# A change to a kernel

A Trainium2 kernel in Tile for eight cores. Each change is traced through the code before it is run; then its result is given, and at the end why.

## The inputs

From the reference program:

~~~python
kernel_name = 'mk_adj_preln_d2_adj_512_f85b59'
def setup_float32(seed: int = 0):
    np.random.seed(seed)
    _w = jnp.asarray
    def _rec_inputs():
        import jax
        import jax.numpy as jnp
        _gk = jax.random.key(0)
        x = -0.0003929 + 0.9999 * jax.random.normal(jax.random.fold_in(_gk, 1), (128, 128, 512), jnp.float32)
        _w = (1.0 + jnp.arange(128, dtype=jnp.float32)) ** -0.5
        _w = _w / _w.mean()
        _pij = jnp.clip(0.0625 * _w[:, None] * _w[None, :], 0.0, 1.0)
        _a = jax.random.uniform(jax.random.fold_in(_gk, 2), (128, 128)) < _pij
        _a = jnp.logical_or(_a, jnp.swapaxes(_a, -1, -2))
        _a = jnp.logical_or(_a, jnp.eye(128, dtype=bool))
        _af = _a.astype(jnp.float32)
        _af = _af * jax.random.uniform(jax.random.fold_in(_gk, 3), (128, 128), jnp.float32, 0.05, 1)
        adj = _af
        return x, adj
    x, adj = _rec_inputs()
    def _L0_gnn_setup():
        import jax, jax.numpy as jnp
        import numpy as np
        B, N, F_IN, F_OUT = (16, 2048, 512, 512)
        key = jax.random.key(0)
        k1, k2, k3 = jax.random.split(key, 3)
        x = jax.random.normal(k1, (B, N, F_IN), dtype=jnp.float32)
        adj = jax.random.uniform(k2, (N, N), dtype=jnp.float32)
        bound = np.sqrt(6.0 / F_OUT)
        weight = jax.random.uniform(k3, (F_IN, F_OUT), dtype=jnp.float32, minval=-bound, maxval=bound)
        bias = jnp.zeros((F_OUT,), dtype=jnp.float32)
        return {'x': x, 'adj': adj, 'weight': weight, 'bias': bias}
    _L0_gnn_all = _L0_gnn_setup()
    _L0_gnn_in = {k: v for k, v in _L0_gnn_all.items() if k in ('weight', 'bias', )}
    del _L0_gnn_all
    def _L1_gnn_setup():
        import jax, jax.numpy as jnp
        import numpy as np
        B, N, D, H = (4, 2048, 512, 8)
        HD = D // H
        key = jax.random.key(0)
        ks = jax.random.split(key, 10)
        x = jax.random.normal(ks[0], (B, N, D), dtype=jnp.float32)
        adj = (jax.random.uniform(ks[1], (N, N)) < 0.1).astype(jnp.float32)
        s = 1.0 / np.sqrt(D)
        Wq = jax.random.normal(ks[2], (D, D), dtype=jnp.float32) * s
        Wk = jax.random.normal(ks[3], (D, D), dtype=jnp.float32) * s
        Wv = jax.random.normal(ks[4], (D, D), dtype=jnp.float32) * s
        Wo = jax.random.normal(ks[5], (D, D), dtype=jnp.float32) * s
        bq = jnp.zeros((D,), jnp.float32)
        bk = jnp.zeros((D,), jnp.float32)
        bv = jnp.zeros((D,), jnp.float32)
        bo = jnp.zeros((D,), jnp.float32)
        return {'x': x, 'adj': adj, 'Wq': Wq, 'bq': bq, 'Wk': Wk, 'bk': bk, 'Wv': Wv, 'bv': bv, 'Wo': Wo, 'bo': bo}
    _L1_gnn_all = _L1_gnn_setup()
    _L1_gnn_in = {k: v for k, v in _L1_gnn_all.items() if k in ('Wq', 'bq', 'Wk', 'bk', 'Wv', 'bv', 'Wo', 'bo', )}
    del _L1_gnn_all
    return {
        "x": x,
        "adj": adj,
        "L0_gnn_weight": _L0_gnn_in["weight"],
        "L0_gnn_bias": _L0_gnn_in["bias"],
        "L1_gnn_Wq": _L1_gnn_in["Wq"],
        "L1_gnn_bq": _L1_gnn_in["bq"],
        "L1_gnn_Wk": _L1_gnn_in["Wk"],
        "L1_gnn_bk": _L1_gnn_in["bk"],
        "L1_gnn_Wv": _L1_gnn_in["Wv"],
        "L1_gnn_bv": _L1_gnn_in["bv"],
        "L1_gnn_Wo": _L1_gnn_in["Wo"],
        "L1_gnn_bo": _L1_gnn_in["bo"],
    }
def setup_inputs():
    return {k: jnp.asarray(v).astype(jnp.bfloat16) for k, v in setup_float32(0).items()}
~~~

## The kernel

This version passes the check below.

~~~python
import heapq
from concourse import mybir
from concourse.libnrt import (
    PhysicalAddress,
    get_dma_mask_from_physical,
    logical_to_physical_core_id,
)
from concourse.masks import make_identity
F32 = mybir.dt.float32
BF16 = mybir.dt.bfloat16
ALU = mybir.AluOpType
ACTF = mybir.ActivationFunctionType
POOL = mybir.EngineType.Pool
ENGINES = {
    mybir.EngineType.PE, mybir.EngineType.DVE, mybir.EngineType.Activation, POOL,
}
NC = 8
B, N, D, H, HD = 128, 128, 512, 8, 64
NB = B // NC
C = D // 128
EPS = 1e-5
GROUPS = (2,) * 8
NV = 8
ND = 6
BUFS = dict(tr=2, o=1, x1c=8)
X = dict(
    x=[2.9, 5.0] + [7.5] * 2 + [10.5] * 4 + [14.0] * 4 + [16.0] * 4,
    at=4.7, b0=3.0, w0=4.8, wq=6.8, wk=9.0, wv=10.5, wo=13.0,
)
PE_, DVE_, ACT_, PL_ = "PE", "DVE", "ACT", "PL"
LAT_X = 0.22
LAT_SELF = {PE_: 0.0, DVE_: 0.13, ACT_: 0.13, PL_: 0.10}
class Plan:
    def __init__(self, bufs):
        self.bufs = bufs
        self.ops = {}
        self.users = {}
    def op(self, key, engines, deps=(), alloc=(), use=(), ready=0.0, due=None):
        self.ops[key] = dict(
            eng=engines, deps=list(deps), alloc=list(alloc), use=list(use) + list(alloc),
            ready=ready, due=due,
        )
        for u in self.ops[key]["use"]:
            self.users.setdefault(u, set()).add(key)
    def run(self):
        ops = self.ops
        succ = {k: [] for k in ops}
        for k, o in ops.items():
            for d in o["deps"]:
                succ[d].append(k)
        due = {}
        def get_due(k):
            st = [k]
            while st:
                k = st[-1]
                if k in due:
                    st.pop()
                    continue
                todo = [s for s in succ[k] if s not in due]
                if todo:
                    st.extend(todo)
                    continue
                o = ops[k]
                v = o["due"] if o["due"] is not None else 1e9
                for s in succ[k]:
                    v = min(v, due[s] - LAT_X)
                due[k] = v - min(o["eng"].values())
                st.pop()
        for k in ops:
            get_due(k)
        engs = [PE_, ACT_, DVE_, PL_]
        free_at = dict.fromkeys(engs, 0.0)
        end, where = {}, {}
        left = {u: set(s) for u, s in self.users.items()}
        freed = {}
        rot = {t: [] for t in self.bufs}
        pend = {e: [] for e in engs}
        for k in sorted(ops, key=lambda k: due[k]):
            for e in ops[k]["eng"]:
                pend[e].append(k)
        out = []
        t = 0.0
        n = len(ops)
        events = [0.0]
        seen = {0.0}
        def push(x):
            x = round(x, 4)
            if x not in seen:
                seen.add(x)
                heapq.heappush(events, x)
        for o in ops.values():
            if o["ready"]:
                push(o["ready"])
        while len(out) < n:
            if not events:
                stuck = [k for k in sorted(ops, key=lambda k: due[k]) if k not in where][:12]
                raise RuntimeError(f"plan is stuck at {t}: {stuck}")
            t = heapq.heappop(events)
            for e in engs:
                if free_at[e] > t + 1e-9:
                    continue
                for k in pend[e]:
                    o = ops[k]
                    if o["ready"] > t + 1e-9:
                        continue
                    ok = True
                    for d in o["deps"]:
                        if d not in end:
                            ok = False
                            break
                        lat = LAT_SELF[e] if where[d] == e else LAT_X
                        if end[d] + lat > t + 1e-6:
                            push(end[d] + lat)
                            ok = False
                            break
                    if not ok:
                        continue
                    for tag, inst in o["alloc"]:
                        r = rot[tag]
                        i = len(r) - self.bufs[tag]
                        if i >= 0:
                            f = freed.get((tag, r[i]))
                            if f is None or f + LAT_X > t + 1e-6:
                                if f is not None:
                                    push(f + LAT_X)
                                ok = False
                                break
                    if not ok:
                        continue
                    for tag, inst in o["alloc"]:
                        rot[tag].append(inst)
                    d = o["eng"][e]
                    where[k] = e
                    end[k] = t + d
                    free_at[e] = t + d
                    push(t + d)
                    for u in o["use"]:
                        left[u].discard(k)
                        freed_t = max(t + d, freed.get(("x",) + u, 0))
                        freed[("x",) + u] = freed_t
                        if not left[u]:
                            freed[u] = freed_t
                    out.append((t, len(out), e, k))
                    for ee in o["eng"]:
                        pend[ee].remove(k)
                    break
        self.end, self.where, self.due = end, where, due
        self.span = max(end.values())
        return [(e, k, t) for t, _, e, k in sorted(out)]
def build(GROUPS, P=7.4, BUFS=None, X=None, flex=True):
    bufs = dict(mm=3, tr=1, s0=1, s1=1, o=2, h1=2, ar=2, xb=2, ahT=2, x1=4, h2=2, x1c=11,
                h2T=2, qT=2, kT=2, t=8, pr=4, pT=4, on=2, oT=2, y=4)
    bufs.update(BUFS or {})
    for i in range(8):
        bufs[f"vt{i}"] = 1
    p = Plan(bufs)
    NB = sum(GROUPS)
    where, first = {}, []
    for k, n in enumerate(GROUPS):
        first.append(len(where))
        for bb in range(n):
            where[len(where)] = (k, bb)
    C, H = 4, 8
    xarr = X["x"]
    def evac(a, d):
        return {ACT_: a, DVE_: d} if flex else {ACT_: a}
    p.op(("at",), {DVE_: 0.3}, ready=X["at"])
    p.op(("cbc",), {PE_: 1.3}, ready=X["wo"], alloc=[("mm", "cbc")])
    p.op(("cbce",), {ACT_: 0.48}, deps=[("cbc",)], use=[("mm", "cbc")])
    for j in range(NB):
        k, bb = where[j]
        f, n = first[k], GROUPS[k]
        p.op(("bs1", j), {DVE_: 0.6}, ready=xarr[j])
        p.op(("ba1", j), {DVE_: 0.07}, deps=[("bs1", j)])
        p.op(("h1", j), {DVE_: 0.26}, deps=[("ba1", j)], alloc=[("h1", j)])
        p.op(("rs1", j), {PL_: 0.78}, deps=[("ba1", j)])
        p.op(("ar", j), {PL_: 0.34}, deps=[("rs1", j), ("at",)], alloc=[("ar", j)])
        p.op(("xb", j), {PL_: 1.1}, ready=max(xarr[j], X["b0"]), alloc=[("xb", j)])
        p.op(("ah", j), {PE_: 0.27}, deps=[("h1", j), ("ar", j)],
             alloc=[("mm", ("ah", j))], use=[("h1", j), ("ar", j)])
        p.op(("ahe", j), evac(0.48, 0.6), deps=[("ah", j)], alloc=[("ahT", j)],
             use=[("mm", ("ah", j))])
        p.op(("w0", j), {PE_: 1.05}, deps=[("ahe", j)], ready=X["w0"],
             alloc=[("mm", ("w0", j))], use=[("ahT", j)])
        p.op(("x1", j), {DVE_: 0.6}, deps=[("w0", j), ("xb", j)], alloc=[("x1", j)],
             use=[("mm", ("w0", j)), ("xb", j)])
        p.op(("bs2", j), {DVE_: 0.6}, deps=[("x1", j)], use=[("x1", j)])
        p.op(("ba2", j), {DVE_: 0.07}, deps=[("bs2", j)])
        p.op(("rs2", j), {PL_: 0.78}, deps=[("ba2", j)])
        p.op(("h2", j), {DVE_: 0.32}, deps=[("rs2", j), ("ba2", j)], alloc=[("h2", j)],
             use=[("x1", j)])
        p.op(("x1c", j), {PL_: 1.1}, deps=[("x1", j), ("cbce",)], alloc=[("x1c", j)],
             use=[("x1", j)])
        p.op(("ht", j), {PE_: 0.27}, deps=[("h2", j)], alloc=[("tr", ("ht", j))],
             use=[("h2", j)])
        p.op(("hte", j), evac(0.48, 0.6),
             deps=[("ht", j)] + ([("hte", f)] if bb else []),
             alloc=[] if bb else [("h2T", k)], use=[("tr", ("ht", j)), ("h2T", k)])
        p.op(("v", j), {PE_: 1.05}, deps=[("hte", j)], ready=X["wv"],
             alloc=[("mm", ("v", j))], use=[("h2T", k)])
        p.op(("ve", j), evac(0.48, 0.6), deps=[("v", j)], alloc=[(f"vt{j % 8}", j)],
             use=[("mm", ("v", j))])
    for k, n in enumerate(GROUPS):
        js = range(first[k], first[k] + n)
        for oc in range(C):
            for w in range(2):
                u = (k, w, oc)
                p.op(("qk",) + u, {PE_: 0.263 * n}, deps=[("hte", j) for j in js],
                     ready=X[("wq", "wk")[w]], alloc=[("mm", ("qk",) + u)], use=[("h2T", k)])
                tag = ("qT", "kT")[w]
                p.op(("qke",) + u, evac(0.145 + 0.107 * n, 0.13 + 0.133 * n),
                     deps=[("qk",) + u] + ([("qke", k, w, 0)] if oc else []),
                     alloc=[] if oc else [(tag, k)],
                     use=[("mm", ("qk",) + u), (tag, k)])
    for b in range(NB):
        k, bb = where[b]
        p.op(("s", b), {PE_: 0.4}, deps=[("qke", k, w, oc) for w in range(2) for oc in range(C)],
             alloc=[("s0", b), ("s1", b)], use=[("qT", k), ("kT", k)])
        for n in range(H):
            p.op(("mx", b, n), {DVE_: 0.21}, deps=[("s", b)], alloc=[("t", (b, n))],
                 use=[(f"s{n // 4}", b)])
            g = n // 4
            lead = n % 4 == 0
            p.op(("ex", b, n), {ACT_: 0.29},
                 deps=[("mx", b, n)] + ([] if lead else [("ex", b, g * 4)]),
                 alloc=[("pr", (b, g))] if lead else [], use=[("t", (b, n)), ("pr", (b, g))])
        for g in range(2):
            p.op(("pt", b, g), {PE_: 0.27}, deps=[("ex", b, g * 4 + i) for i in range(4)],
                 alloc=[("tr", ("pt", b, g))], use=[("pr", (b, g))])
            p.op(("pte", b, g), evac(0.48, 0.6), deps=[("pt", b, g)], alloc=[("pT", (b, g))],
                 use=[("tr", ("pt", b, g))])
            p.op(("pv", b, g), {PE_: 0.15}, deps=[("pte", b, g), ("ve", b)],
                 alloc=[("o", (b, g))], use=[("pT", (b, g)), (f"vt{b % 8}", b)])
            p.op(("rec", b, g), {DVE_: 0.09}, deps=[("pv", b, g)], use=[("o", (b, g))])
            p.op(("mul", b, g), {DVE_: 0.34},
                 deps=[("rec", b, g)] + ([("mul", b, 0)] if g else []),
                 alloc=[] if g else [("on", b)], use=[("o", (b, g)), ("on", b)])
        p.op(("ot", b), {PE_: 0.27}, deps=[("mul", b, 0), ("mul", b, 1)],
             alloc=[("tr", ("ot", b))], use=[("on", b)])
        p.op(("ote", b), evac(0.48, 0.6), deps=[("ot", b)], alloc=[("oT", b)],
             use=[("tr", ("ot", b))])
        p.op(("wo", b), {PE_: 1.05}, deps=[("ote", b), ("cbce",)], alloc=[("mm", ("wo", b))],
             use=[("oT", b)])
        p.op(("y", b), {DVE_: 0.6}, deps=[("wo", b), ("x1c", b)], alloc=[("y", b)],
             use=[("mm", ("wo", b)), ("x1c", b)], due=b * P)
        p.op(("ship", b), {PL_: 0.4}, deps=[("y", b)], use=[("y", b)], due=b * P + 1)
    return p
def input_shard_spec():
    return {"x": (("core_a", "core_b", "hbm"), None, None)}
def kernel(tc, ins, outs):
    nc = tc.nc
    out = outs[0]
    pid = nc.sync.partition_id()
    is0 = pid == 0
    plan = build(GROUPS, P=3, BUFS=BUFS, X=X)
    order = plan.run()
    bufs = plan.bufs
    where, first = {}, []
    for k, n in enumerate(GROUPS):
        first.append(len(where))
        for bb in range(n):
            where[len(where)] = (k, bb)
    def w_view(name):
        return ins[name][:, :].rearrange("(c p) o -> p c o", p=128)
    with (
        tc.sbuf_pool(name="const", bufs=1) as const,
        tc.sbuf_pool(name="recvp", bufs=1) as recvp,
        tc.sbuf_pool(name="xp", bufs=1) as xp,
        tc.sbuf_pool(name="work", bufs=2) as work,
        tc.sbuf_pool(name="small", bufs=8) as small,
        tc.psum_pool(name="psum", bufs=1) as psum,
    ):
        recv = [
            nc.dram_tensor(f"recv{b}", [NC - 1, 128, D], BF16).ap()
            if b < ND
            else recvp.tile([128, NC - 1, D], BF16, name=f"recv{b}")[:]
            for b in range(NB)
        ]
        adj = const.tile([128, 128], BF16, name="adj")
        nc.sync.dma_start(out=adj[:], in_=ins["adj"][:, :])
        xs = {}
        def load_x(b, n):
            t = xp.tile([128, n, D], BF16, name=f"x{b}")
            nc.sync.dma_start(
                out=t[:], in_=ins["x"][b : b + n, :, :].rearrange("b n d -> n b d")
            )
            for k in range(n):
                xs[b + k] = t[:, k, :]
        wt = {}
        def load_w(key, name, eng):
            wt[key] = const.tile([128, C, D], BF16, name=key)
            eng.dma_start(out=wt[key][:], in_=w_view(name))
        load_x(0, 1)
        b0bc = const.tile([128, D], BF16, name="b0bc")
        nc.sync.dma_start(
            out=b0bc[:], in_=ins["L0_gnn_bias"][None, :].to_broadcast((128, D))
        )
        load_w("w0", "L0_gnn_weight", nc.sync)
        load_x(1, 1)
        load_w("wq", "L1_gnn_Wq", nc.sync)
        load_x(2, 2)
        load_w("wk", "L1_gnn_Wk", nc.sync)
        load_w("wv", "L1_gnn_Wv", nc.sync)
        borow = const.tile([1, D], BF16, name="borow")
        nc.scalar.dma_start(out=borow[:], in_=ins["L1_gnn_bo"][None, :])
        colb = const.tile([128, 3, C], BF16, name="colb")
        with nc.allow_non_contiguous_dma(reason="three 512-element bias columns"):
            for j, nm in enumerate(("L1_gnn_bq", "L1_gnn_bk", "L1_gnn_bv")):
                nc.scalar.dma_start(
                    out=colb[:, j, :], in_=ins[nm].rearrange("(c p) -> p c", p=128)
                )
        load_x(4, 4)
        load_w("wo", "L1_gnn_Wo", nc.sync)
        load_x(8, 4)
        load_x(12, 4)
        identf = const.tile([128, 128], F32, name="identf")
        make_identity(nc, identf[:])
        mhalf = const.tile([128, 4], F32, name="mhalf")
        nc.vector.memset(mhalf[:], -0.5)
        ones1 = const.tile([1, 128], BF16, name="ones1")
        nc.vector.memset(ones1[:], 1.0)
        warm = const.tile([1, 1], F32, name="warm")
        nc.scalar.activation(warm[:], mhalf[0:1, 0:1], ACTF.Exp)
        colf = const.tile([128, 3, C], F32, name="colf")
        deg = const.tile([128, 1], F32, name="deg")
        nc.vector.reduce_sum(deg[:], adj[:], axis=mybir.AxisListType.X)
        degc = const.tile([128, 1], F32, name="degc")
        nc.vector.tensor_scalar_max(degc[:], deg[:], 1e-37)
        dis0 = const.tile([128, 1], F32, name="dis0")
        nc.gpsimd.tensor_tensor(dis0[:], degc[:], mhalf[:, 0:1], ALU.pow)
        gt = const.tile([128, 1], F32, name="gt")
        nc.vector.tensor_scalar(gt[:], deg[:], 0.0, None, ALU.is_gt)
        bias8 = const.tile([128, 128], F32, name="bias8")
        om = const.tile([128, 128], F32, name="om")
        nc.vector.tensor_scalar(om[:], adj[:], -1.0, 1.0, ALU.mult, ALU.add)
        nc.vector.tensor_scalar(bias8[:], om[:], -1.0e9, 8.0, ALU.mult, ALU.mult)
        dis = const.tile([128, 1], F32, name="dis")
        nc.vector.tensor_mul(dis[:], dis0[:], gt[:])
        an = const.tile([128, 128], F32, name="an")
        nc.vector.tensor_scalar(an[:], adj[:], dis[:], None, ALU.mult)
        ident = const.tile([128, 128], BF16, name="ident")
        nc.vector.tensor_copy(ident[:], identf[:])
        cbc = const.tile([128, D], F32, name="cbc")
        vts = [const.tile([128, H, HD + 1], BF16, name=f"v{i}") for i in range(NV)]
        for v in vts:
            nc.gpsimd.memset(v[:, :, HD : HD + 1], 1.0)
        def mm(shape, name):
            return psum.tile(shape, F32, name=name, tag="mm", bufs=bufs["mm"])
        def trt(name):
            return psum.tile([128, C, 128], BF16, name=name, tag="tr", bufs=bufs["tr"])
        def sb(name, shape, dt=BF16):
            return work.tile(shape, dt, name=name, bufs=bufs[name])
        T = {}
        def copy(eng, dst, src):
            if eng == ACT_:
                nc.scalar.copy(dst, src)
            else:
                nc.vector.tensor_copy(dst, src)
        def rstd(mv):
            ve = small.tile([128, 1], F32, name="ve")
            nc.gpsimd.tensor_scalar_add(ve[:], mv[:, 1:2], EPS)
            rs = small.tile([128, 1], F32, name="rs")
            nc.gpsimd.tensor_tensor(rs[:], ve[:], mhalf[:, 0:1], ALU.pow)
            return rs
        def f_at(eng):
            atp = mm([128, 128], "atp")
            nc.tensor.transpose(atp[:], an[:], identf[:])
            T["at"] = const.tile([128, 128], F32, name="at")
            nc.vector.tensor_scalar(T["at"][:], atp[:], dis[:], None, ALU.mult)
        def f_cbc(eng):
            nc.vector.tensor_copy(colf[:], colb[:])
            bvb = const.tile([128, C, 128], BF16, name="bvb")
            nc.vector.tensor_copy(
                bvb[:], colb[:, 2, :].unsqueeze(2).to_broadcast((128, C, 128))
            )
            cp = T["cp"] = mm([128, D], "cp")
            for c in range(C):
                nc.tensor.matmul(
                    cp[:], lhsT=bvb[:, c, :], rhs=wt["wo"][:, c, :], start=c == 0, stop=False
                )
            nc.tensor.matmul(cp[:], lhsT=ones1[:], rhs=borow[:], start=False, stop=True)
        def f_cbce(eng):
            nc.scalar.copy(cbc[:], T.pop("cp")[:])
        def f_bs(eng, src, key):
            st = T["st", key] = small.tile([128, 6], F32, name="st")
            nc.vector.bn_stats(st[:], src)
        def f_ba(eng, key):
            mv = T["mv", key] = small.tile([128, 2], F32, name="mv")
            nc.vector.bn_aggr(mv[:], T.pop(("st", key))[:])
        def f_bs1(eng, j):
            f_bs(eng, xs[j], (1, j))
        def f_ba1(eng, j):
            f_ba(eng, (1, j))
        def f_bs2(eng, j):
            f_bs(eng, T["x1", j][:], (2, j))
        def f_ba2(eng, j):
            f_ba(eng, (2, j))
        def f_h1(eng, j):
            h1 = T["h1", j] = sb("h1", [128, D])
            nc.vector.tensor_scalar(
                h1[:], xs[j], T["mv", (1, j)][:, 0:1], 0.0, ALU.subtract, ALU.max
            )
        def f_rs1(eng, j):
            T["rs", (1, j)] = rstd(T["mv", (1, j)])
        def f_rs2(eng, j):
            T["rs", (2, j)] = rstd(T["mv", (2, j)])
        def f_ar(eng, j):
            ar = T["ar", j] = sb("ar", [128, 128])
            nc.gpsimd.tensor_scalar(
                ar[:], T["at"][:], T.pop(("rs", (1, j)))[:], 1.0, ALU.mult, ALU.mult
            )
        def f_xb(eng, j):
            xb = T["xb", j] = sb("xb", [128, D], F32)
            nc.gpsimd.tensor_tensor(xb[:], xs[j], b0bc[:], ALU.add)
        def f_ah(eng, j):
            h1, ar = T.pop(("h1", j)), T.pop(("ar", j))
            ahp = T["ahp", j] = mm([128, C, 128], "ahp")
            for c in range(C):
                nc.tensor.matmul(
                    ahp[:, c, :], lhsT=h1[:, c * 128 : (c + 1) * 128], rhs=ar[:],
                    start=True, stop=True,
                )
        def f_ahe(eng, j):
            ahT = T["ahT", j] = sb("ahT", [128, C, 128])
            copy(eng, ahT[:], T.pop(("ahp", j))[:])
        def f_w0(eng, j):
            ahT = T.pop(("ahT", j))
            x1p = T["x1p", j] = mm([128, D], "x1p")
            for c in range(C):
                nc.tensor.matmul(
                    x1p[:], lhsT=ahT[:, c, :], rhs=wt["w0"][:, c, :],
                    start=c == 0, stop=c == C - 1,
                )
        def f_x1(eng, j):
            x1 = T["x1", j] = sb("x1", [128, D])
            nc.vector.tensor_add(x1[:], T.pop(("x1p", j))[:], T.pop(("xb", j))[:])
        def f_h2(eng, j):
            mv, rs = T.pop(("mv", (2, j))), T.pop(("rs", (2, j)))
            h2 = T["h2", j] = sb("h2", [128, D])
            nc.vector.tensor_scalar(
                h2[:], T["x1", j][:], mv[:, 0:1], rs[:], ALU.subtract, ALU.mult
            )
        def f_x1c(eng, j):
            x1c = T["x1c", j] = sb("x1c", [128, D], F32)
            nc.gpsimd.tensor_tensor(x1c[:], T["x1", j][:], cbc[:], ALU.add)
        def f_ht(eng, j):
            h2 = T.pop(("h2", j))
            htp = T["htp", j] = trt("htp")
            for c in range(C):
                nc.tensor.transpose(
                    htp[:, c, :], h2[:, c * 128 : (c + 1) * 128], ident[:]
                )
        GW = max(GROUPS) * 128
        def f_hte(eng, j):
            k, bb = where[j]
            if bb == 0:
                T["h2T", k] = sb("h2T", [128, C, GW])
            dst = T["h2T", k][:, :, bb * 128 : (bb + 1) * 128]
            if eng == ACT_:
                nc.scalar.activation(dst, T.pop(("htp", j))[:], ACTF.Relu)
            else:
                nc.vector.tensor_scalar_max(dst, T.pop(("htp", j))[:], 0.0)
        def f_qk(eng, k, which, oc):
            key = ("wq", "wk")[which]
            n = GROUPS[k] * 128
            h2T = T["h2T", k]
            p = T["qkp", k, which, oc] = mm([128, n], "qkp")
            for c in range(C):
                nc.tensor.matmul(
                    p[:], lhsT=wt[key][:, c, oc * 128 : (oc + 1) * 128], rhs=h2T[:, c, 0:n],
                    start=c == 0, stop=c == C - 1,
                )
        def f_qke(eng, k, which, oc):
            tag = ("qT", "kT")[which]
            n = GROUPS[k] * 128
            if oc == 0:
                T[tag, k] = sb(tag, [128, C, GW])
            dst, p = T[tag, k][:, oc, 0:n], T.pop(("qkp", k, which, oc))
            bias = colf[:, which, oc : oc + 1]
            if eng == ACT_:
                nc.scalar.activation(dst, p[:], ACTF.Identity, bias=bias)
            else:
                nc.vector.tensor_scalar(dst, p[:], bias, None, ALU.add)
        def f_v(eng, b):
            k, bb = where[b]
            p = T["vp", b] = mm([128, H, HD], "vp")
            for c in range(C):
                nc.tensor.matmul(
                    p[:].rearrange("p h d -> p (h d)"),
                    lhsT=T["h2T", k][:, c, bb * 128 : (bb + 1) * 128], rhs=wt["wv"][:, c, :],
                    start=c == 0, stop=c == C - 1,
                )
        def f_ve(eng, b):
            copy(eng, vts[b % NV][:, :, 0:HD], T.pop(("vp", b))[:])
        def f_s(eng, b):
            k, bb = where[b]
            qT, kT = T["qT", k], T["kT", k]
            tok = slice(bb * 128, (bb + 1) * 128)
            sp = T["sp", b] = [
                psum.tile([128, C, 128], F32, name=f"sp{par}", tag=f"s{par}", bufs=bufs["s0"])
                for par in range(2)
            ]
            for oc in range(C):
                for par in range(2):
                    half = slice(par * 64, par * 64 + 64)
                    nc.tensor.matmul(
                        sp[par][:, oc, :], lhsT=qT[half, oc, tok], rhs=kT[half, oc, tok],
                        start=True, stop=True,
                    )
        def f_mx(eng, b, n):
            par, oc = n // 4, n % 4
            t = T["t", b, n] = sb("t", [128, 128], F32)
            nm = T["nm", b, n] = small.tile([128, 1], F32, name="nm", bufs=16)
            nc.vector.tensor_tensor_reduce(
                out=t[:], in0=T["sp", b][par][:, oc, :], in1=bias8[:], scale=-0.125,
                scalar=3.0e38, op0=ALU.add, op1=ALU.min, accum_out=nm[:],
            )
        def f_ex(eng, b, n):
            par, oc = n // 4, n % 4
            if oc == 0:
                T["pr", b, par] = sb("pr", [128, 4, 128])
            nc.scalar.activation(
                T["pr", b, par][:, oc, :], T.pop(("t", b, n))[:], ACTF.Exp,
                bias=T.pop(("nm", b, n))[:], scale=-1.0,
            )
        def f_pt(eng, b, g):
            pr = T.pop(("pr", b, g))
            ptp = T["ptp", b, g] = trt("ptp")
            for i in range(4):
                nc.tensor.transpose(ptp[:, i, :], pr[:, i, :], ident[:])
        def f_pte(eng, b, g):
            pT = T["pT", b, g] = sb("pT", [128, 4, 128])
            copy(eng, pT[:], T.pop(("ptp", b, g))[:])
        def f_pv(eng, b, g):
            pT, vt = T.pop(("pT", b, g)), vts[b % NV]
            op = T["op", b, g] = psum.tile(
                [128, 4, HD + 1], F32, name="op", tag="o", bufs=bufs["o"]
            )
            for i in range(4):
                nc.tensor.matmul(
                    op[:, i, :], lhsT=pT[:, i, :], rhs=vt[:, 2 * i + g, :],
                    start=True, stop=True,
                )
        def f_rec(eng, b, g):
            rec = T["rec", b, g] = small.tile([128, 4, 1], F32, name="rec")
            nc.vector.reciprocal(rec[:], T["op", b, g][:, :, HD : HD + 1])
        def f_mul(eng, b, g):
            if g == 0:
                T["on", b] = sb("on", [128, 4, 2, HD])
            nc.vector.tensor_mul(
                T["on", b][:, :, g, :], T.pop(("op", b, g))[:, :, 0:HD],
                T.pop(("rec", b, g))[:].to_broadcast((128, 4, HD)),
            )
        def f_ot(eng, b):
            onf = T.pop(("on", b))[:].rearrange("p h g d -> p (h g d)")
            otp = T["otp", b] = trt("otp")
            for c in range(C):
                nc.tensor.transpose(otp[:, c, :], onf[:, c * 128 : (c + 1) * 128], ident[:])
        def f_ote(eng, b):
            oT = T["oT", b] = sb("oT", [128, C, 128])
            copy(eng, oT[:], T.pop(("otp", b))[:])
        def f_wo(eng, b):
            oT = T.pop(("oT", b))
            yp = T["yp", b] = mm([128, D], "yp")
            for c in range(C):
                nc.tensor.matmul(
                    yp[:], lhsT=oT[:, c, :], rhs=wt["wo"][:, c, :],
                    start=c == 0, stop=c == C - 1,
                )
        def f_y(eng, b):
            y = T["y", b] = sb("y", [128, D])
            nc.vector.tensor_add(y[:], T.pop(("yp", b))[:], T.pop(("x1c", b))[:])
            nc.sync.dma_start(out=out[b, :, :], in_=y[:], cond=is0)
        def f_ship(eng, b):
            y = T.pop(("y", b))
            for arm in tc.SwitchCoreId([POOL], n=128):
                rank = arm.logical % NC
                root_phys = logical_to_physical_core_id(arm.logical - rank, arm.node_id_4)
                root = PhysicalAddress.from_phys(root_phys, arm.node_id_4)
                if rank == 0:
                    if b == 0:
                        cc.wait_entry_barrier(synchronizes=[])
                    total = 0
                    for r in range(1, NC):
                        src = logical_to_physical_core_id(arm.logical + r, arm.node_id_4)
                        total += bin(get_dma_mask_from_physical(src, root_phys)).count("1")
                    cc.wait_inc(cc.sems[b], total, acquire=[recv[b]])
                else:
                    cc.remote_dma(
                        recv[b][rank - 1, :, :] if b < ND else recv[b][:, rank - 1, :],
                        y[:], remote_sem=cc.sems[b],
                        pid=root.pnc, routing_id=root.rid,
                        dma_engine_mask=get_dma_mask_from_physical(arm.pa.phys, root_phys),
                    )
            pat = "(r b) n d -> b r n d" if b < ND else "(r b) n d -> b n r d"
            ov = out[:, :, :].rearrange(pat, r=NC)[b]
            nc.sync.dma_start(
                out=ov[1:NC, :, :] if b < ND else ov[:, 1:NC, :], in_=recv[b], cond=is0
            )
        emit = {k[2:]: f for k, f in locals().items() if k.startswith("f_")}
        with tc.collective(
            replica_groups=[list(range(NC))], shared_outs=recv, sems=NB,
        ) as cc, tc.manual_schedule(engines=ENGINES):
            for eng, key, _ in order:
                emit[key[0]](eng, *key[1:])
~~~

## The check

Each version is built for the chip and then run in the instruction-level simulator with its race detector on. The run must end, and the outputs must be finite and agree with the reference within bounds. A version can fail by a data race, a semaphore race, a deadlock, NaN or inf, wrong values, a read of memory that it has not written, or a refusal by the build. The simulator fills memory that was never written with NaN and refuses most reads of bytes that still belong to an earlier tile. Tile gives a tile its slot at its first write; tiles of one tag take their slots in the order in which the code first writes them, while other ready work may be reordered; a deadlock over slots is found when the kernel is built.

## Change 1, to the kernel above

~~~diff
--- before.py
+++ after.py
@@ -19,14 +19,14 @@
 NB = B // NC
 C = D // 128
 EPS = 1e-5
-GROUPS = (2,) * 8
+GROUPS = (2, 2, 2, 2, 2, 2, 2, 2)
 NV = 8
 ND = 6
-BUFS = dict(tr=2, o=1, x1c=8)
-X = dict(
-    x=[2.9, 5.0] + [7.5] * 2 + [10.5] * 4 + [14.0] * 4 + [16.0] * 4,
-    at=4.7, b0=3.0, w0=4.8, wq=6.8, wk=9.0, wv=10.5, wo=13.0,
-)
+BUFS = dict(tr=2, o=1)
+WARM = 8
+PACE = 4
+BIAS = {}
+X = {'x': [2.95, 3.3, 7.6, 7.6, 12.8, 12.8, 12.8, 12.8, 16.0, 16.0, 16.0, 16.0, 17.7, 17.7, 17.7, 17.7], 'adj': 2.3, 'b0': 5.25, 'w0': 4.9, 'wq': 6.8, 'wk': 9.2, 'colb': 9.7, 'wv': 11.2, 'wo': 14.5, 'bv': 14.8}
 PE_, DVE_, ACT_, PL_ = "PE", "DVE", "ACT", "PL"
 LAT_X = 0.22
 LAT_SELF = {PE_: 0.0, DVE_: 0.13, ACT_: 0.13, PL_: 0.10}
@@ -35,6 +35,7 @@
         self.bufs = bufs
         self.ops = {}
         self.users = {}
+        self.bias = {}
     def op(self, key, engines, deps=(), alloc=(), use=(), ready=0.0, due=None):
         self.ops[key] = dict(
             eng=engines, deps=list(deps), alloc=list(alloc), use=list(use) + list(alloc),
@@ -69,6 +70,8 @@
         for k in ops:
             get_due(k)
         engs = [PE_, ACT_, DVE_, PL_]
+        for k in ops:
+            due[k] += self.bias.get(k[0], 0.0)
         free_at = dict.fromkeys(engs, 0.0)
         end, where = {}, {}
         left = {u: set(s) for u, s in self.users.items()}
@@ -147,13 +150,14 @@
         self.end, self.where, self.due = end, where, due
         self.span = max(end.values())
         return [(e, k, t) for t, _, e, k in sorted(out)]
-def build(GROUPS, P=7.4, BUFS=None, X=None, flex=True):
-    bufs = dict(mm=3, tr=1, s0=1, s1=1, o=2, h1=2, ar=2, xb=2, ahT=2, x1=4, h2=2, x1c=11,
+def build(GROUPS, P=7.4, BUFS=None, X=None, flex=True, BIAS=None):
+    bufs = dict(mm=3, tr=1, s0=1, s1=1, o=2, h1=2, ar=2, xb=2, ahT=2, x1=4, h2=2, x1c=8,
                 h2T=2, qT=2, kT=2, t=8, pr=4, pT=4, on=2, oT=2, y=4)
     bufs.update(BUFS or {})
     for i in range(8):
         bufs[f"vt{i}"] = 1
     p = Plan(bufs)
+    p.bias = BIAS or {}
     NB = sum(GROUPS)
     where, first = {}, []
     for k, n in enumerate(GROUPS):
@@ -164,8 +168,19 @@
     xarr = X["x"]
     def evac(a, d):
         return {ACT_: a, DVE_: d} if flex else {ACT_: a}
-    p.op(("at",), {DVE_: 0.3}, ready=X["at"])
-    p.op(("cbc",), {PE_: 1.3}, ready=X["wo"], alloc=[("mm", "cbc")])
+    p.op(("deg",), {DVE_: 0.2}, ready=X["adj"])
+    p.op(("degc",), {DVE_: 0.07}, deps=[("deg",)])
+    p.op(("dpow",), {PL_: 0.51}, deps=[("degc",)])
+    p.op(("dgt",), {DVE_: 0.07}, deps=[("deg",)])
+    p.op(("dis",), {DVE_: 0.07}, deps=[("dpow",), ("dgt",)])
+    p.op(("an",), {DVE_: 0.2}, deps=[("dis",)])
+    p.op(("atp",), {PE_: 0.21}, deps=[("an",)], alloc=[("mm", "atp")])
+    p.op(("at",), {DVE_: 0.26}, deps=[("atp",)], use=[("mm", "atp")])
+    p.op(("b8",), {DVE_: 0.28}, ready=X["adj"])
+    p.op(("ident",), {DVE_: 0.14}, ready=2.4)
+    p.op(("colf",), {DVE_: 0.07}, ready=X["colb"])
+    p.op(("bvb",), {DVE_: 0.34}, ready=X["bv"])
+    p.op(("cbc",), {PE_: 1.3}, ready=X["wo"], deps=[("bvb",)], alloc=[("mm", "cbc")])
     p.op(("cbce",), {ACT_: 0.48}, deps=[("cbc",)], use=[("mm", "cbc")])
     for j in range(NB):
         k, bb = where[j]
@@ -175,7 +190,8 @@
         p.op(("h1", j), {DVE_: 0.26}, deps=[("ba1", j)], alloc=[("h1", j)])
         p.op(("rs1", j), {PL_: 0.78}, deps=[("ba1", j)])
         p.op(("ar", j), {PL_: 0.34}, deps=[("rs1", j), ("at",)], alloc=[("ar", j)])
-        p.op(("xb", j), {PL_: 1.1}, ready=max(xarr[j], X["b0"]), alloc=[("xb", j)])
+        p.op(("xb", j), {PL_: 1.1}, deps=[("ar", j)], ready=max(xarr[j], X["b0"]),
+             alloc=[("xb", j)])
         p.op(("ah", j), {PE_: 0.27}, deps=[("h1", j), ("ar", j)],
              alloc=[("mm", ("ah", j))], use=[("h1", j), ("ar", j)])
         p.op(("ahe", j), evac(0.48, 0.6), deps=[("ah", j)], alloc=[("ahT", j)],
@@ -191,9 +207,9 @@
              use=[("x1", j)])
         p.op(("x1c", j), {PL_: 1.1}, deps=[("x1", j), ("cbce",)], alloc=[("x1c", j)],
              use=[("x1", j)])
-        p.op(("ht", j), {PE_: 0.27}, deps=[("h2", j)], alloc=[("tr", ("ht", j))],
+        p.op(("ht", j), {PE_: 0.27}, deps=[("h2", j), ("ident",)], alloc=[("tr", ("ht", j))],
              use=[("h2", j)])
-        p.op(("hte", j), evac(0.48, 0.6),
+        p.op(("hte", j), evac(0.48, 0.34),
              deps=[("ht", j)] + ([("hte", f)] if bb else []),
              alloc=[] if bb else [("h2T", k)], use=[("tr", ("ht", j)), ("h2T", k)])
         p.op(("v", j), {PE_: 1.05}, deps=[("hte", j)], ready=X["wv"],
@@ -209,7 +225,7 @@
                      ready=X[("wq", "wk")[w]], alloc=[("mm", ("qk",) + u)], use=[("h2T", k)])
                 tag = ("qT", "kT")[w]
                 p.op(("qke",) + u, evac(0.145 + 0.107 * n, 0.13 + 0.133 * n),
-                     deps=[("qk",) + u] + ([("qke", k, w, 0)] if oc else []),
+                     deps=[("qk",) + u, ("colf",)] + ([("qke", k, w, 0)] if oc else []),
                      alloc=[] if oc else [(tag, k)],
                      use=[("mm", ("qk",) + u), (tag, k)])
     for b in range(NB):
@@ -217,7 +233,7 @@
         p.op(("s", b), {PE_: 0.4}, deps=[("qke", k, w, oc) for w in range(2) for oc in range(C)],
              alloc=[("s0", b), ("s1", b)], use=[("qT", k), ("kT", k)])
         for n in range(H):
-            p.op(("mx", b, n), {DVE_: 0.21}, deps=[("s", b)], alloc=[("t", (b, n))],
+            p.op(("mx", b, n), {DVE_: 0.21}, deps=[("s", b), ("b8",)], alloc=[("t", (b, n))],
                  use=[(f"s{n // 4}", b)])
             g = n // 4
             lead = n % 4 == 0
@@ -227,7 +243,7 @@
         for g in range(2):
             p.op(("pt", b, g), {PE_: 0.27}, deps=[("ex", b, g * 4 + i) for i in range(4)],
                  alloc=[("tr", ("pt", b, g))], use=[("pr", (b, g))])
-            p.op(("pte", b, g), evac(0.48, 0.6), deps=[("pt", b, g)], alloc=[("pT", (b, g))],
+            p.op(("pte", b, g), evac(0.48, 0.34), deps=[("pt", b, g)], alloc=[("pT", (b, g))],
                  use=[("tr", ("pt", b, g))])
             p.op(("pv", b, g), {PE_: 0.15}, deps=[("pte", b, g), ("ve", b)],
                  alloc=[("o", (b, g))], use=[("pT", (b, g)), (f"vt{b % 8}", b)])
@@ -237,7 +253,7 @@
                  alloc=[] if g else [("on", b)], use=[("o", (b, g)), ("on", b)])
         p.op(("ot", b), {PE_: 0.27}, deps=[("mul", b, 0), ("mul", b, 1)],
              alloc=[("tr", ("ot", b))], use=[("on", b)])
-        p.op(("ote", b), evac(0.48, 0.6), deps=[("ot", b)], alloc=[("oT", b)],
+        p.op(("ote", b), evac(0.48, 0.34), deps=[("ot", b)], alloc=[("oT", b)],
              use=[("tr", ("ot", b))])
         p.op(("wo", b), {PE_: 1.05}, deps=[("ote", b), ("cbce",)], alloc=[("mm", ("wo", b))],
              use=[("oT", b)])
@@ -252,7 +268,7 @@
     out = outs[0]
     pid = nc.sync.partition_id()
     is0 = pid == 0
-    plan = build(GROUPS, P=3, BUFS=BUFS, X=X)
+    plan = build(GROUPS, P=PACE, BUFS=BUFS, X=X, BIAS=BIAS)
     order = plan.run()
     bufs = plan.bufs
     where, first = {}, []
@@ -279,38 +295,41 @@
         adj = const.tile([128, 128], BF16, name="adj")
         nc.sync.dma_start(out=adj[:], in_=ins["adj"][:, :])
         xs = {}
-        def load_x(b, n):
+        def load_x(b, n, eng=nc.sync):
             t = xp.tile([128, n, D], BF16, name=f"x{b}")
-            nc.sync.dma_start(
+            eng.dma_start(
                 out=t[:], in_=ins["x"][b : b + n, :, :].rearrange("b n d -> n b d")
             )
             for k in range(n):
                 xs[b + k] = t[:, k, :]
         wt = {}
-        def load_w(key, name, eng):
+        def load_w(key, name, eng=nc.sync):
             wt[key] = const.tile([128, C, D], BF16, name=key)
             eng.dma_start(out=wt[key][:], in_=w_view(name))
-        load_x(0, 1)
+        def load_col(j, name):
+            with nc.allow_non_contiguous_dma(reason="a 512-element bias column"):
+                nc.sync.dma_start(
+                    out=colb[:, j, :], in_=ins[name].rearrange("(c p) -> p c", p=128)
+                )
+        colb = const.tile([128, 3, C], BF16, name="colb")
         b0bc = const.tile([128, D], BF16, name="b0bc")
+        borow = const.tile([1, D], BF16, name="borow")
+        load_x(0, 1, nc.scalar)
+        load_x(1, 1)
+        load_w("w0", "L0_gnn_weight", nc.scalar)
         nc.sync.dma_start(
             out=b0bc[:], in_=ins["L0_gnn_bias"][None, :].to_broadcast((128, D))
         )
-        load_w("w0", "L0_gnn_weight", nc.sync)
-        load_x(1, 1)
-        load_w("wq", "L1_gnn_Wq", nc.sync)
+        load_w("wq", "L1_gnn_Wq", nc.scalar)
         load_x(2, 2)
-        load_w("wk", "L1_gnn_Wk", nc.sync)
-        load_w("wv", "L1_gnn_Wv", nc.sync)
-        borow = const.tile([1, D], BF16, name="borow")
-        nc.scalar.dma_start(out=borow[:], in_=ins["L1_gnn_bo"][None, :])
-        colb = const.tile([128, 3, C], BF16, name="colb")
-        with nc.allow_non_contiguous_dma(reason="three 512-element bias columns"):
-            for j, nm in enumerate(("L1_gnn_bq", "L1_gnn_bk", "L1_gnn_bv")):
-                nc.scalar.dma_start(
-                    out=colb[:, j, :], in_=ins[nm].rearrange("(c p) -> p c", p=128)
-                )
+        load_w("wk", "L1_gnn_Wk")
+        load_col(0, "L1_gnn_bq")
+        load_col(1, "L1_gnn_bk")
+        load_w("wv", "L1_gnn_Wv")
         load_x(4, 4)
-        load_w("wo", "L1_gnn_Wo", nc.sync)
+        load_w("wo", "L1_gnn_Wo")
+        nc.sync.dma_start(out=borow[:], in_=ins["L1_gnn_bo"][None, :])
+        load_col(2, "L1_gnn_bv")
         load_x(8, 4)
         load_x(12, 4)
         identf = const.tile([128, 128], F32, name="identf")
@@ -319,27 +338,18 @@
         nc.vector.memset(mhalf[:], -0.5)
         ones1 = const.tile([1, 128], BF16, name="ones1")
         nc.vector.memset(ones1[:], 1.0)
+        junk = const.tile([128, D], BF16, name="junk")
+        nc.vector.memset(junk[:], 1.0)
         warm = const.tile([1, 1], F32, name="warm")
         nc.scalar.activation(warm[:], mhalf[0:1, 0:1], ACTF.Exp)
         colf = const.tile([128, 3, C], F32, name="colf")
-        deg = const.tile([128, 1], F32, name="deg")
-        nc.vector.reduce_sum(deg[:], adj[:], axis=mybir.AxisListType.X)
-        degc = const.tile([128, 1], F32, name="degc")
-        nc.vector.tensor_scalar_max(degc[:], deg[:], 1e-37)
-        dis0 = const.tile([128, 1], F32, name="dis0")
-        nc.gpsimd.tensor_tensor(dis0[:], degc[:], mhalf[:, 0:1], ALU.pow)
-        gt = const.tile([128, 1], F32, name="gt")
-        nc.vector.tensor_scalar(gt[:], deg[:], 0.0, None, ALU.is_gt)
-        bias8 = const.tile([128, 128], F32, name="bias8")
-        om = const.tile([128, 128], F32, name="om")
-        nc.vector.tensor_scalar(om[:], adj[:], -1.0, 1.0, ALU.mult, ALU.add)
-        nc.vector.tensor_scalar(bias8[:], om[:], -1.0e9, 8.0, ALU.mult, ALU.mult)
-        dis = const.tile([128, 1], F32, name="dis")
-        nc.vector.tensor_mul(dis[:], dis0[:], gt[:])
-        an = const.tile([128, 128], F32, name="an")
-        nc.vector.tensor_scalar(an[:], adj[:], dis[:], None, ALU.mult)
+        deg, degc, gt, dis0, dis = (
+            const.tile([128, 1], F32, name=n) for n in ("deg", "degc", "gt", "dis0", "dis")
+        )
+        an, at, om, bias8 = (
+            const.tile([128, 128], F32, name=n) for n in ("an", "at", "om", "bias8")
+        )
         ident = const.tile([128, 128], BF16, name="ident")
-        nc.vector.tensor_copy(ident[:], identf[:])
         cbc = const.tile([128, D], F32, name="cbc")
         vts = [const.tile([128, H, HD + 1], BF16, name=f"v{i}") for i in range(NV)]
         for v in vts:
@@ -362,17 +372,40 @@
             rs = small.tile([128, 1], F32, name="rs")
             nc.gpsimd.tensor_tensor(rs[:], ve[:], mhalf[:, 0:1], ALU.pow)
             return rs
+        wp = mm([128, D], "wp")
+        for _ in range(WARM):
+            nc.tensor.matmul(wp[:], lhsT=junk[:, 0:128], rhs=junk[:], start=True, stop=True)
+        def f_deg(eng):
+            nc.vector.reduce_sum(deg[:], adj[:], axis=mybir.AxisListType.X)
+        def f_degc(eng):
+            nc.vector.tensor_scalar_max(degc[:], deg[:], 1e-37)
+        def f_dpow(eng):
+            nc.gpsimd.tensor_tensor(dis0[:], degc[:], mhalf[:, 0:1], ALU.pow)
+        def f_dgt(eng):
+            nc.vector.tensor_scalar(gt[:], deg[:], 0.0, None, ALU.is_gt)
+        def f_dis(eng):
+            nc.vector.tensor_mul(dis[:], dis0[:], gt[:])
+        def f_an(eng):
+            nc.vector.tensor_scalar(an[:], adj[:], dis[:], None, ALU.mult)
+        def f_atp(eng):
+            atp = T["atp"] = mm([128, 128], "atp")
+            nc.tensor.transpose(atp[:], an[:], identf[:])
         def f_at(eng):
-            atp = mm([128, 128], "atp")
-            nc.tensor.transpose(atp[:], an[:], identf[:])
-            T["at"] = const.tile([128, 128], F32, name="at")
-            nc.vector.tensor_scalar(T["at"][:], atp[:], dis[:], None, ALU.mult)
+            nc.vector.tensor_scalar(at[:], T.pop("atp")[:], dis[:], None, ALU.mult)
+        def f_b8(eng):
+            nc.vector.tensor_scalar(om[:], adj[:], -1.0, 1.0, ALU.mult, ALU.add)
+            nc.vector.tensor_scalar(bias8[:], om[:], -1.0e9, 8.0, ALU.mult, ALU.mult)
+        def f_ident(eng):
+            nc.vector.tensor_copy(ident[:], identf[:])
+        def f_colf(eng):
+            nc.vector.tensor_copy(colf[:, 0:2, :], colb[:, 0:2, :])
+        def f_bvb(eng):
+            T["bvb"] = const.tile([128, C, 128], BF16, name="bvb")
+            nc.vector.tensor_copy(
+                T["bvb"][:], colb[:, 2, :].unsqueeze(2).to_broadcast((128, C, 128))
+            )
         def f_cbc(eng):
-            nc.vector.tensor_copy(colf[:], colb[:])
-            bvb = const.tile([128, C, 128], BF16, name="bvb")
-            nc.vector.tensor_copy(
-                bvb[:], colb[:, 2, :].unsqueeze(2).to_broadcast((128, C, 128))
-            )
+            bvb = T["bvb"]
             cp = T["cp"] = mm([128, D], "cp")
             for c in range(C):
                 nc.tensor.matmul(
@@ -407,7 +440,7 @@
         def f_ar(eng, j):
             ar = T["ar", j] = sb("ar", [128, 128])
             nc.gpsimd.tensor_scalar(
-                ar[:], T["at"][:], T.pop(("rs", (1, j)))[:], 1.0, ALU.mult, ALU.mult
+                ar[:], at[:], T.pop(("rs", (1, j)))[:], 1.0, ALU.mult, ALU.mult
             )
         def f_xb(eng, j):
             xb = T["xb", j] = sb("xb", [128, D], F32)
~~~

### Trace

1. Hunks in order.
 - Constants: `GROUPS` is spelled out with the same value. `x1c=8` leaves `BUFS`. `WARM`, `PACE`, `BIAS` appear. `X` gets new arrival estimates.
 - `Plan`: a bias is added to `due`.
 - `build`: the default `x1c` goes from 11 to 8. New ops `deg`, `degc`, `dpow`, `dgt`, `dis`, `an`, `atp`, `b8`, `ident`, `colf`, `bvb`. `xb` now depends on `ar`. Costs of `hte`, `pte`, `ote` change. Dependencies on `ident`, `colf`, `b8` are added.
 - Loads: some move to `nc.scalar`, and `colb` is loaded by three `load_col` calls.
 - Set-up: `junk` is added, the adjacency chain moves into `f_` functions, and warm matmuls write a `mm` tile `wp`.
 - `f_at`, `f_cbc`, `f_ar` use the moved names.

2. Ring depths. `BUFS = dict(tr=2, o=1)` over the default `x1c=8` gives `x1c` 8 as before. GROUPS sums to 16. PSUM holds mm 3 + tr 2 + s0 1 + s1 1 + o 1 = 8 banks, each tile at most 2 KiB (`wp` is 512 fp32 = 2048 B). That equals the eight banks the Trainium skill's PSUM page gives per partition. SBUF grows by `junk`, 1 KiB a partition, which is small.

3. Warm matmuls. `nc.tensor.matmul(wp[:], lhsT=junk[:, 0:128], rhs=junk[:], start=True, stop=True)` runs eight times. `junk` is written by `nc.vector.memset(junk[:], 1.0)` before it. K=128, M=128, N=512: legal, one bank. Does a tile that nobody reads keep its slot? Its accessors are the eight matmuls only, so its release follows them. The plan does not count `wp`, yet it is the first of the `mm` tag and waits for nothing, so later `mm` tiles only wait for work already at the head of PE. Stale accumulate bits are no concern, since every later group in that bank opens with `start=True` or is a transpose.

4. Adjacency chain, by who writes first.
 - `deg` is written by `f_deg`, read by `f_degc` (dep `deg`) and `f_dgt` (dep `deg`).
 - `dis0` is written by `f_dpow` on Pool from `degc` and `mhalf`, both SBUF.
 - `dis` waits for `dpow` and `dgt`; `an` for `dis`; `atp` for `an`.
 - `f_at` pops `T["atp"]`, reads PSUM on DVE, and writes `at`, which `f_ar` reads with dep `("at",)`.

 The plan emits an op only once its deps have ended, so code order puts each write before its reads. `adj` and `identf` are filled outside the plan, before the loop. No Pool instruction touches PSUM.

5. `bias8`, `ident`, `colf`. `f_mx` reads `bias8`; every `mx` has dep `("b8",)`. `ident` is read by `f_ht` (dep added), and by `f_pt`, `f_ot`, which have no direct dep. Can `pt` come first? `pt` needs `ex`, `mx`, `s`, `qke`, `qk`, `hte`, `ht`: closed through `ht`. `f_colf` now copies only `colf[:, 0:2, :]`, leaving column 2 unwritten. The reader is `colf[:, which, oc : oc + 1]` with `which` 0 or 1, so column 2 is never read.

6. `bvb` and `cbc`. `f_bvb` reads `colb[:, 2, :]`, loaded by `load_col(2, ...)`, and stores `T["bvb"]`; `cbc` has dep `("bvb",)`. `f_cbc` opens with `start=c == 0` and closes with the `ones1` row. `colb` and `borow` are created before the loads. Values match: `L1_gnn_bq`, `bk`, `bv` at 0, 1, 2.

7. Loads on two queues. `load_x(0, 1, nc.scalar)`, `w0` and `wq` go through ACT. Each fills its own const or `xp` tile once; consumers are tracked by Tile's semaphores. The two HWDGE issuers need no order between them, as no destination is shared. `load_col(j)` writes disjoint columns of one tile. None transposes through the crossbar.

8. Can the plan stick over `mm`? x1(4) needs x1c(0), which needs `cbce`, which needs an `mm` slot; w0(4), w0(5), w0(6) could hold all three. Times: x for 4..7 at 12.8; bs1 ends 13.4; ba1 about 13.6; rs1 about 14.6; ar about 15.0; ah(4) from about 15.3. `bvb` starts near 14.8 and ends near 15.15, so `cbc` can start near 15.4 and its due is far earlier than w0(4)'s. Three w0's cannot precede it. The new dep of `xb` on `ar` makes no ring, since `ar` never needs `xb`.

9. Rings that the plan does not count: `st`, `mv`, `ve`, `rs` in `small`, eight each, shared by layer 1 and layer 2. Could `ba1` or `rs1` run eight tiles ahead of the `h1` or `ar` that frees a slot? `rs1` depends on `ba1` alone, so it can run ahead on an idle Pool, while `ar` is bounded by its ring of 2. Arrivals 8..11 at 16.0 and 12..15 at 17.7 come in quickly; around 20 to 24 µs `ar` may stand near 6 to 10, with `rs1` heading for 15. Live count comes near eight. How strictly the manual schedule keeps engine order under such a wait is not in the printed lines. The old version had the same unmodelled rings with all of x by 16.0, so the exposure is similar in kind but the new order is not derived here exactly. This stays open as a possible slot deadlock.

10. `mv` likewise: `T["mv", (1, j)]` is kept in the dictionary, but its release follows its accessors `h1` and `rs1`, so the dictionary itself holds no slot. `nm` has 16 against `t` 8, which covers it.

11. The tail. `f_y`, `f_ship`, `recv`, the sems and their counts are untouched. The order of `ship` comes from one plan that all cores share, and each batch has its own semaphore, so a changed order cannot mix increments.

12. Weighing. Data flow closes everywhere: each moved name has a plan dep, and values are unchanged. The riskiest new access is `f_ar`'s read of `at`, closed by `deps=[("rs1", j), ("at",)]`. The one open matter is the uncounted `small` rings under a new order, possible and not certain. The forecast is a pass, with deadlock as the runner-up.

Verdict before the run: it passes the check (chance of passing: 71 in 100).

### Result

The version deadlocked.

~~~text
concourse.bass_interp.DeadlockException: Deadlock detected!
Tile mv_1063 (needed by I-1064, InstBNStatsAggregate from kernel.py::422) is waiting for a slot of tag 'mv' (without tag= or offset=, a tile's tag is its name) of pool 'small' (bufs=8); all of that tag's slots are held by mv_489, mv_495, mv_512, mv_747, mv_762, mv_775, mv_815, mv_827.
If the tiles on a line above must be live at the same time, raise bufs= for their tag or give some of them another tag.
Core 0, ins I-1066, InstTensorTensor from kernel.py::605 deadlocked waiting for instruction I-1064, InstBNStatsAggregate from kernel.py::422 to start in instruction I-1066
Core 0, ins I-1067, InstDMACopy from kernel.py::606 deadlocked waiting for instruction I-1066, InstTensorTensor from kernel.py::605 to complete in instruction I-1067
Core 0, ins I-1074, InstTensorScalarPtr from kernel.py::371 deadlocked waiting for instruction I-1064, InstBNStatsAggregate from kernel.py::422 to complete in instruction I-1074
Core 0, ins I-1076, InstTensorTensor from kernel.py::373 deadlocked waiting for instruction I-1074, InstTensorScalarPtr from kernel.py::371 to complete in instruction I-1076
Core 0, ins I-1090, InstTensorCopy from kernel.py::368 deadlocked waiting for instruction I-1066, InstTensorTensor from kernel.py::605 to start in instruction I-1090
Core 0, ins I-1097, InstBNStatsAggregate from kernel.py::422 deadlocked waiting for instruction I-1064, InstBNStatsAggregate from kernel.py::422 to start in instruction I-1097
Core 0, ins I-1097, InstBNStatsAggregate from kernel.py::422 deadlocked waiting for instruction I-1090, InstTensorCopy from kernel.py::368 to start in instruction I-1097
Core 0, ins I-1098, BassTileSwitchBlock from kernel.py::609 deadlocked waiting for instruction I-1066, InstTensorTensor from kernel.py::605 to complete in instruction I-1098
[cut]
~~~

## Trying a fix

Step 9 found this: tag 'mv' is among its uncounted rings. mv_1063, needed by I-1064 in f_ba, waits for one of eight held slots, while I-1066 in f_y waits behind I-1064. Both layers allocate 2 x 16 = 32 tiles each of st, mv, ve and rs.

~~~diff
--- before.py
+++ after.py
@@ -284,5 +284,5 @@
         tc.sbuf_pool(name="xp", bufs=1) as xp,
         tc.sbuf_pool(name="work", bufs=2) as work,
-        tc.sbuf_pool(name="small", bufs=8) as small,
+        tc.sbuf_pool(name="small", bufs=32) as small,
         tc.psum_pool(name="psum", bufs=1) as psum,
     ):
~~~

With 32 slots, none of st, mv, ve and rs ever waits for a release, since each has exactly 32 tiles. The rec ring stays bounded by the single o slot, and nm by the eight t slots. The extra space is a few KiB a partition; counted tiles come to roughly 182 KiB of about 208. A fault hidden behind this deadlock, in the new order of PSUM or sends, is the remaining risk, and a small one. Chance of passing: 90 in 100.

The patched version passed the check.

The pass confirms that 32 slots in `small` remove the deadlock, with nothing else changed; the patched version was not run on a chip. It cures the fault for the check: each of the four tags has a slot for every tile, and no order is added. It gives up a little SBUF, spent on `rec` too. The try's 182 KiB was too low: recounted, the tiles come to about 191 KiB a partition with the deeper pool, still under about 208. Counting these rings in `Plan`, with an `alloc` on `ba1` and `ba2` for `mv`, is another place, untested.

## Why change 1 failed

Two rules decide together: by the check text, a tile gets its slot at its first write, and tiles of one tag are first written in code order; and under `tc.manual_schedule` each listed engine keeps the written order, so a `ba` that waits for a slot holds up everything written after it on DVE. `Plan` gives `ba1` and `ba2` no `alloc`, so it may order a `ba` before the ops that free a slot. The ring closes when each release that the `ba` waits for depends in turn on work that stands behind the `ba`. The message shows one such piece of work held up, `f_y` on DVE; its printed part does not name the accessors that would have freed the eight tiles. Before the change the slots were equally few; only the order made by the old `X`, `P=3`, costs and dependencies avoided a closed ring.

On a chip. The build stops while the instructions are being ordered, so no program exists and nothing reaches a chip.

The trace in hindsight. Step 9 reached the right place and let it go. It leaned on "similar in kind" and left "a possible slot deadlock" open under a forecast of a pass. Its "Live count comes near eight" is too loose where one slot decides: at the low end of its own figures, `ar` finished through 6 and `rs1` through 15 would leave the `rs` of tiles 7 to 15, nine against eight, before any of layer 2. It made no such count for `mv`, the tag that failed.

Step 9 said that the rings are shared by both layers but left layer 2 out of its count; there `mv` lives until `h2`, itself held to a ring of 2. Step 10 turned away from `mv`: "the dictionary itself holds no slot" is true, but the pending accessors hold it, and it names only `h1` and `rs1`.

The planner and its inputs are printed in full, so the order could have been derived. Step 8's times are estimates for one tile, not a run of the planner. The patched version passed with only the pool's depth changed, so no second fault in the new order was hidden from this check.

To carry over. When a change alters the inputs of a planner that fixes engine order, list every pool tag the planner does not count and compare its slots with the most tiles that can be live. Where the slots are fewer, check whether each release that could give the waiting first write a slot depends on work ordered behind that write: then it deadlocks, and otherwise it only waits. That an earlier order fitted proves nothing for the new one.
